# A change to a kernel

A Trainium2 kernel in Tile. Each change is traced through the code before it is run; then its result is given, and at the end why.

## The inputs

From the reference program:

~~~python
kernel_name = 'mk_conv_preact_d4_conv_nchw96_d9a9c3'
~~~

The reference program's inputs, by name, type and shape:

~~~text
x: float32 [4, 96, 128, 128]
L0_conv_in_proj_w: float32 [192, 96]
L0_conv_conv_w: float32 [96, 1, 3, 3]
L0_conv_conv_b: float32 [96]
L0_conv_x_proj_w: float32 [2, 8, 96]
L0_conv_dt_proj_w: float32 [2, 96, 6]
L0_conv_dt_proj_b: float32 [2, 96]
L0_conv_A_logs: float32 [192, 1]
L0_conv_Ds: float32 [192]
L0_conv_out_norm_w: float32 [96]
L0_conv_out_norm_b: float32 [96]
L0_conv_out_proj_w: float32 [96, 96]
L0_conv_scale_w: float32 [1, 96, 1, 1]
L1_conv_conv0_w: float32 [32, 32, 3, 3]
L1_conv_conv0_b: float32 [32]
L1_conv_conv05_w: float32 [64, 64, 1, 1]
L1_conv_conv05_b: float32 [64]
L1_conv_conv1_w: float32 [64, 64, 1, 1]
L1_conv_conv1_b: float32 [64]
L1_conv_conv2_w: float32 [96, 96, 3, 3]
L1_conv_conv2_b: float32 [96]
L1_conv_alpha_w1: float32 [8, 32]
L1_conv_alpha_b1: float32 [8]
L1_conv_alpha_w2: float32 [1, 8]
L1_conv_alpha_b2: float32 [1]
L1_conv_gfreq_w1: float32 [8, 32]
L1_conv_gfreq_b1: float32 [8]
L1_conv_gfreq_w2: float32 [128, 8]
L1_conv_gfreq_b2: float32 [128]
L1_conv_gsp_w1: float32 [8, 32]
L1_conv_gsp_b1: float32 [8]
L1_conv_gsp_w2: float32 [64, 8]
L1_conv_gsp_b2: float32 [64]
L1_conv_gfft_w1: float32 [8, 32]
L1_conv_gfft_b1: float32 [8]
L1_conv_gfft_w2: float32 [128, 8]
L1_conv_gfft_b2: float32 [128]
L2_conv_weight: float32 [96, 96, 3, 3]
L2_conv_bias: float32 [96]
L2_conv_offset_w: float32 [18, 96, 3, 3]
L2_conv_offset_b: float32 [18]
L2_conv_mask_w: float32 [9, 96, 3, 3]
L2_conv_mask_b: float32 [9]
L3_conv_ln_w: float32 [96]
L3_conv_ln_b: float32 [96]
L3_conv_in_w: float32 [4, 384, 96]
L3_conv_conv_w: float32 [4, 192, 4]
L3_conv_conv_b: float32 [4, 192]
L3_conv_xp_w: float32 [4, 38, 192]
L3_conv_dt_w: float32 [4, 192, 6]
L3_conv_dt_b: float32 [4, 192]
L3_conv_A_log: float32 [4, 192, 16]
L3_conv_Dp: float32 [4, 192]
L3_conv_out_w: float32 [4, 96, 192]
~~~

## The kernel

This version passes the check below. Parts that the changes do not touch are left out, as marked.

~~~python
from contextlib import ExitStack
from types import SimpleNamespace
import numpy as np
import concourse.bass as bass
import concourse.tile as tile
from concourse import mybir
from concourse._compat import with_exitstack
F32 = mybir.dt.float32
F32R = mybir.dt.float32r
I32 = mybir.dt.int32
AF = mybir.ActivationFunctionType
ALU = mybir.AluOpType
AX = mybir.AxisListType
PSUM = bass.MemoryType.PSUM
DRAM = bass.MemoryType.DRAM
C, H, W = 96, 128, 128
L = H * W
CH = 512
NCH = L // CH
PAD = 4
HW = 64
LQ = HW * HW
DS = 16
R6 = 6
NG = 12
MAGIC = 12582912.0
EXP_LN = "natural_log_exp_and_others"
def lanes(ap, n):
    return ap.unsqueeze(2).to_broadcast([ap.shape[0], ap.shape[1], n])
def image(ap):
    return ap.rearrange("c (h w) -> c h w", w=W)
class Net:
    def __init__(self, tc, a):
        self.tc, self.nc, self.a = tc, tc.nc, a
    def load(self, pool, src, shape, name, bufs=None):
        t = pool.tile(shape, F32, name=name, tag=name, bufs=bufs)
        self.nc.sync.dma_start(out=t, in_=src)
        return t
    def constants(self, pool):
        a = self.a
        self.ident = self.load(pool, a["k_ident"], [128, 128], "ident")
        self.gavg = self.load(pool, a["k_gavg"], [C, C], "gavg")
        self.cavg = self.load(pool, a["k_cavg"], [C, C], "cavg")
        self.ones = self.load(pool, a["k_ones"], [C, C], "ones")
        self.eps = pool.tile([128, 1], F32, name="eps")
        self.nc.vector.memset(self.eps, 1e-5)
    def stats_tile(self, pool):
        return pool.tile([C, NCH, 6], F32, name="stats", tag="stats", bufs=2)
    def group_norm(self, stats, pool, psum, tag):
        nc = self.nc
        mv = pool.tile([C, 2], F32, name="gn_mv", tag="gn_mv", bufs=2)
        nc.vector.bn_aggr(mv, stats.rearrange("c n s -> c (n s)"))
        pg = psum.tile([C, CH], F32, name="gn_p", tag=tag)
        nc.tensor.matmul(out=pg[:, 0:1], lhsT=self.gavg, rhs=mv[:, 0:1], start=True, stop=True)
        d = pool.tile([C, 4], F32, name="gn_d", tag="gn_d", bufs=2)
# ... lines 56 to 59 left out
        pv = psum.tile([C, CH], F32, name="gn_p", tag=tag)
        nc.tensor.matmul(out=pv[:, 0:1], lhsT=self.gavg, rhs=d[:, 3:4], start=True, stop=True)
        s = pool.tile([C, 4], F32, name="gn_s", tag="gn_s", bufs=2)
        nc.scalar.activation(s[:, 2:3], pv[:, 0:1], AF.Sqrt, bias=self.eps[:C], scale=1.0)
        nc.vector.reciprocal(s[:, 0:1], s[:, 2:3])
        nc.vector.tensor_mul(s[:, 3:4], d[:, 0:1], s[:, 0:1])
        nc.vector.tensor_scalar_mul(s[:, 1:2], s[:, 3:4], -1.0)
        return s[:, 0:1], s[:, 1:2], mv[:, 0:1]
    def normalise(self, dst, src, scale, shift):
        nc = self.nc
        step = 2048
        for i in range(L // step):
            s = slice(i * step, (i + 1) * step)
            if i % 2:
                nc.scalar.activation(dst[:, s], src[:, s], AF.Identity, bias=shift, scale=scale)
            else:
                nc.vector.tensor_scalar(dst[:, s], src[:, s], scale, shift, ALU.mult, ALU.add)
    def conv9(self, ps, wt, src, r0, nr=CH // W):
        p3 = ps.rearrange("m (r w) -> m r w", w=W)
        taps = [(0, 0)] + [(y, x) for y in (-1, 0, 1) for x in (-1, 0, 1) if (y, x) != (0, 0)]
        for n, (y, x) in enumerate(taps):
            ra, rb = max(r0, -y), min(r0 + nr, H - y)
            ca, cb = max(0, -x), min(W, W - x)
            self.nc.tensor.matmul(
                out=p3[:, ra - r0 : rb - r0, ca:cb],
# ... lines 85 to 88 left out
            )
    def softplus(self, out, tmp, ps, bias):
        nc = self.nc
        nc.scalar.activation(tmp, ps, AF.Abs, bias=bias, scale=1.0)
        nc.scalar.activation(tmp, tmp, AF.Exp, scale=-1.0)
        nc.scalar.activation(tmp, tmp, AF.Ln, bias=1.0, scale=1.0)
        nc.vector.tensor_scalar(out, ps, bias, 0.0, ALU.add, ALU.max)
        nc.gpsimd.tensor_tensor(out, out, tmp, ALU.add)
    def channel_norm(self, y, pool, psum, tag):
        nc = self.nc
        pm = psum.tile([C, CH], F32, name="cn_m", tag=tag)
        nc.tensor.matmul(out=pm, lhsT=self.cavg, rhs=y, start=True, stop=True)
        yc = pool.tile([C, CH], F32, name="cn_y", tag="cn_y")
        nc.vector.tensor_tensor(yc, y, pm, ALU.subtract)
        sq = pool.tile([C, CH], F32, name="cn_s", tag="cn_s")
        nc.scalar.activation(sq, yc, AF.Square)
        pv = psum.tile([C, CH], F32, name="cn_v", tag=tag)
        nc.tensor.matmul(out=pv, lhsT=self.cavg, rhs=sq, start=True, stop=True)
        nc.scalar.activation(sq, pv, AF.Ln, bias=self.eps[:C], scale=1.0)
        nc.scalar.activation(sq, sq, AF.Exp, scale=-0.5)
        nc.gpsimd.tensor_tensor(yc, yc, sq, ALU.mult)
        return yc
    def new_image(self, pool):
        return pool.tile([C, L + PAD], F32, name="img", tag="img")
    def layer0(self, xin):
        tc, nc, a = self.tc, self.nc, self.a
        xn = self.new_image(self.img)
        sz_d = self.dram.tile([C, L], F32, name="sz_d", tag="sz_d")
# ... lines 117 to 122 left out
        with ExitStack() as es:
            scratch = es.enter_context(tc.tile_pool(name="l0x", bufs=1))
            wp = es.enter_context(tc.tile_pool(name="l0w", bufs=1))
            ps = es.enter_context(tc.tile_pool(name="l0p", bufs=2, space=PSUM))
# ... lines 127 to 131 left out
            xpd = wp.tile([R6, 2, C], F32, name="l0_xpd")
            nc.sync.dma_start(out=xpd, in_=a["L0_conv_x_proj_w"][:, 0:R6, :].rearrange("k r c -> r k c"))
            wc = wp.tile([C, 9, C], F32, name="l0_wc")
# ... lines 135 to 138 left out
            negA = wp.tile([C, 2], F32, name="l0_A")
            nc.scalar.activation(negA, v[:, 3:5], AF.Exp)
            nc.vector.tensor_scalar_mul(negA, negA, -1.0)
            dsum = wp.tile([C, 1], F32, name="l0_D")
            nc.vector.tensor_add(dsum, v[:, 5:6], v[:, 6:7])
            wd = wp.tile([C, 2, C], F32, name="l0_wd")
            wbc = wp.tile([C, 4, C], F32, name="l0_wbc")
            for k in range(2):
                pw = ps.tile([C, CH], F32, name="l0_pw", tag="a")
# ... lines 148 to 157 left out
            with tc.tile_pool(name="l0a", bufs=2) as wa:
                for g in range(8):
                    sz = wa.tile([C, 4, CH], F32, name="l0_sz", tag="sz")
                    for j in range(4):
                        t = 4 * g + j
                        s = slice(t * CH, (t + 1) * CH)
                        pc = ps.tile([C, CH], F32, name="l0_pc", tag="a")
                        self.conv9(pc, wc, xn3, 4 * t)
                        nc.scalar.activation(u[:, s], pc, AF.Silu, bias=v[:, 0:1], scale=1.0)
                        pz = ps.tile([C, CH], F32, name="l0_pz", tag="b")
# ... lines 168 to 174 left out
            with tc.tile_pool(name="l0b", bufs=2) as wb:
                nc.scalar.preload_act_table_set(EXP_LN)
                for k in range(2):
                    prev = None
                    for n in range(NCH):
# ... lines 180 to 182 left out
                        pd = ps.tile([C, CH], F32, name="l0_pd", tag="a")
                        nc.tensor.matmul(out=pd, lhsT=wd[:, k, :], rhs=uc, start=True, stop=True)
                        pB = ps.tile([C, CH], F32, name="l0_pB", tag="b")
                        nc.tensor.matmul(out=pB, lhsT=wbc[:, 2 * k, :], rhs=uc, start=True, stop=True)
                        pC = ps.tile([C, CH], F32, name="l0_pC", tag="c")
                        nc.tensor.matmul(out=pC, lhsT=wbc[:, 2 * k + 1, :], rhs=uc, start=True, stop=True)
                        dl = wb.tile([C, CH], F32, name="l0_dl", tag="dl")
                        tmp = wb.tile([C, CH], F32, name="l0_tmp", tag="tmp")
                        self.softplus(dl, tmp, pd, v[:, 1 + k : 2 + k])
                        dA = wb.tile([C, CH], F32, name="l0_dA", tag="dA")
                        nc.scalar.activation(dA, dl, AF.Exp, scale=negA[:, k : k + 1])
                        du = wb.tile([C, CH], F32, name="l0_du", tag="du")
                        nc.gpsimd.tensor_tensor(du, dl, uc, ALU.mult)
                        nc.vector.tensor_tensor(du, du, pB, ALU.mult)
                        h = wb.tile([C, CH], F32, name="l0_h", tag="h")
# ... lines 198 to 208 left out
                        prev = wb.tile([C, 1], F32, name="l0_e", tag="edge")
# ... lines 210 to 222 left out
                        po = ps.tile([C, CH], F32, name="l0_po", tag="a")
# ... lines 224 to 227 left out
    def layer1(self, x, stats):
        tc, nc, a = self.tc, self.nc, self.a
        mix_d = [self.dram.tile([4, 32, L], F32, name=f"mix{i}", tag=f"mix{i}") for i in range(2)]
        cat_d = self.dram.tile([C, L], F32, name="cat_d", tag="cat_d")
        st1 = self.stats_tile(self.small)
        with ExitStack() as es:
            scratch = es.enter_context(tc.tile_pool(name="l1x", bufs=1))
            wp = es.enter_context(tc.tile_pool(name="l1w", bufs=1))
            w0 = self.load(wp, a["l1_c0T"], [32, 9, 32], "l1_c0")
            wmix = wp.tile([C, 128], F32, name="l1_mix")
# ... lines 238 to 241 left out
            mixb = wp.tile([128, 128], F32, name="l1_mixb")
# ... lines 243 to 247 left out
            ab2 = wp.tile([128, 1], F32, name="l1_ab2")
# ... lines 249 to 254 left out
            g1 = wp.tile([128, 256], F32, name="l1_g1")
            g2 = wp.tile([128, 256], F32, name="l1_g2")
            xn = self.new_image(scratch)
            with tc.tile_pool(name="l1p", bufs=2, space=PSUM) as ps, tc.tile_pool(
                name="l1a", bufs=2
            ) as wa:
                scale, shift, mean = self.group_norm(stats, self.small, ps, "a")
                self.normalise(xn, x, scale, shift)
                gap = wp.tile([C, 1], F32, name="l1_gap")
                nc.vector.tensor_scalar(gap, mean, scale, shift, ALU.mult, ALU.add)
                def hidden(p0, c0, j):
                    ph = ps.tile([128, CH], F32, name="l1_ph", tag="a")
                    nc.tensor.matmul(
                        out=ph[:8, 0:1], lhsT=m1[p0 : p0 + 32, c0 : c0 + 8], rhs=gap[p0 : p0 + 32, :],
                        start=True, stop=True,
                    )
                    hd = wp.tile([8, 1], F32, name=f"l1_h{j}")
                    nc.scalar.activation(hd, ph[:8, 0:1], AF.Relu, bias=b1[:, j : j + 1], scale=1.0)
                    return hd
                def gates(p0, j, o2, n):
                    hd = hidden(p0, 0, j)
                    pg = ps.tile([128, CH], F32, name="l1_pg", tag="a")
                    nc.tensor.matmul(out=pg[:1, :n], lhsT=hd, rhs=m2[:, o2 : o2 + n], start=True, stop=True)
                    row = wp.tile([1, n], F32, name=f"l1_row{j}")
                    nc.vector.tensor_tensor(row, pg[:1, :n], b2[:, o2 : o2 + n], ALU.add)
                    return row
                row = gates(0, 0, 0, 64)
                pq = ps.tile([128, CH], F32, name="l1_pq", tag="b")
                nc.tensor.matmul(out=pq[:32, :32], lhsT=row[:, 32:64], rhs=row[:, 0:32], start=True, stop=True)
                gt = wp.tile([C, 128], F32, name="l1_gt")
# ... lines 285 to 288 left out
                for j, p0 in ((1, 32), (2, 64)):
                    row = gates(p0, j, 64 + 128 * (j - 1), 128)
                    pq = ps.tile([128, CH], F32, name="l1_pq", tag="b")
# ... lines 292 to 303 left out
                hb = wp.tile([8, 128], F32, name="l1_hb")
                nc.vector.tensor_copy(hb, hd.to_broadcast([8, 128]))
                pa = ps.tile([128, CH], F32, name="l1_pa", tag="a")
                nc.tensor.matmul(out=pa[:, 0:1], lhsT=hb, rhs=m2[:, 320:321], start=True, stop=True)
                ph = wp.tile([128, 6], F32, name="l1_phase")
# ... lines 309 to 312 left out
                rn = wp.tile([128, 2], F32, name="l1_rn")
# ... lines 314 to 320 left out
                ev = wp.tile([128, 2, 128], F32, name="l1_ev")
                for j in range(2):
                    nc.vector.tensor_scalar_mul(ev[:, j, :], evec, ph[:, 4 + j : 5 + j])
                pG = ps.tile([128, CH], F32, name="l1_pG", tag="b")
# ... lines 325 to 330 left out
                for g in range(8):
                    cols = slice(g * 2048, (g + 1) * 2048)
                    for i, p0 in enumerate((32, 64)):
                        mx = wa.tile([128, 4, CH], F32, name="l1_mx", tag=f"mx{i}")
                        for j in range(4):
                            t = 4 * g + j
                            pm = ps.tile([128, CH], F32, name="l1_pm", tag="a")
# ... lines 338 to 349 left out
                    c0 = wa.tile([32, 4, CH], F32, name="l1_c0o", tag="c0")
                    for j in range(4):
                        t = 4 * g + j
                        pc = ps.tile([128, CH], F32, name="l1_pc", tag="b")
# ... lines 354 to 360 left out
            with tc.tile_pool(name="l1q", bufs=2, space=PSUM) as ps, tc.tile_pool(
# ... lines 362 to 372 left out
            with tc.tile_pool(name="l1r", bufs=4, space=PSUM) as ps:
                for t in range(NCH):
                    s = slice(t * CH, (t + 1) * CH)
                    pc = ps.tile([C, CH], F32, name="l1_p2", tag="a")
# ... lines 377 to 382 left out
    def spectra(self, mix, dst, real, rs, fd, bias, ps, wt):
# ... lines 384 to 388 left out
        NB = 4
        for ob in range(32 // NB):
            im = wt.tile([128, 4, NB, W], F32, name="sp_in", tag="in")
            for q in range(4):
                nc.sync.dma_start(out=im[:, q], in_=m4[:, q, ob * NB : (ob + 1) * NB, :])
            res = wt.tile([128, NB, W], F32, name="sp_out", tag="out")
            for n in range(NB):
                o = ob * NB + n
                pA = ps.tile([128, 2, 256], F32, name="sp_a", tag="a")
# ... lines 398 to 400 left out
                tA = wt.tile([128, 2, 256], F32, name="sp_ta", tag="ta")
                nc.vector.tensor_copy(tA, pA)
                pB = ps.tile([128, 2, 256], F32, name="sp_b", tag="b")
# ... lines 404 to 410 left out
                tB = wt.tile([128, 2, 128], F32, name="sp_tb", tag="tb")
# ... lines 412 to 416 left out
                pC = ps.tile([128, CH], F32, name="sp_c", tag="c")
                nc.tensor.matmul(out=pC[:nk, :256], lhsT=tB[:, 0, :nk], rhs=r1, start=True, stop=False)
                nc.tensor.matmul(out=pC[:nk, :256], lhsT=tB[:, 1, :nk], rhs=r2, start=False, stop=True)
                tC = wt.tile([128, 256], F32, name="sp_tc", tag="tc")
                nc.vector.tensor_copy(tC[:nk, :], pC[:nk, :256])
                pD = ps.tile([128, CH], F32, name="sp_d", tag="d")
# ... lines 423 to 429 left out
                else:
                    nc.tensor.matmul(out=pD[:, :256], lhsT=tC[:, 0:128], rhs=r1, start=True, stop=False)
                    nc.tensor.matmul(out=pD[:, :256], lhsT=tC[:, 128:256], rhs=r2, start=False, stop=True)
                    sq = wt.tile([128, 256], F32, name="sp_sq", tag="sq")
# ... lines 434 to 437 left out
    def layer2(self, x, stats):
        tc, nc, a = self.tc, self.nc, self.a
        quad_d = self.dram.tile([(H - 1) * W, 4 * C], F32, name="quad_d", tag="quad_d")
        x_d = self.dram.tile([C, L], F32, name="x_d", tag="x_d")
        st1 = self.stats_tile(self.small)
        RB = 32
        K9 = RB * 9
        with ExitStack() as es:
            wp = es.enter_context(tc.tile_pool(name="l2w", bufs=1))
# ... lines 447 to 451 left out
            by = wp.tile([128, H * 9], F32, name="l2_by")
            nc.sync.dma_start(out=by, in_=a["k_by"].partition_broadcast(128))
            idx = wp.tile([128, H * 9], I32, name="l2_idx")
            w4 = wp.tile([128, H * 9, 4], F32, name="l2_w4")
            with tc.tile_pool(name="l2p", bufs=2, space=PSUM) as ps, tc.tile_pool(
                name="l2a", bufs=1
            ) as wa:
# ... lines 459 to 462 left out
                GR = 4
                q4 = quad_d.rearrange("(y x) e -> x y e", x=W)
                for y0 in range(0, H - 1, GR):
                    nr = min(GR, H - 1 - y0)
                    qt = wa.tile([128, GR, 4 * C], F32, name="l2_qt", tag="qt", bufs=2)
                    for r in range(nr + 1):
                        pt = ps.tile([128, 2, C], F32, name="l2_pt", tag="b")
# ... lines 470 to 479 left out
                for blk in range(H // RB):
                    off = wa.tile([128, RB, 41], F32, name="l2_off", tag="off")
                    for t in range(RB // 4):
                        r0 = blk * RB + 4 * t
                        po = ps.tile([128, CH], F32, name="l2_po", tag="a")
                        self.conv9(po[:41, :], woff, xn3, r0)
                        ot = wa.tile([41, CH], F32, name="l2_ot", tag="ot", bufs=2)
# ... lines 487 to 492 left out
                        pt = ps.tile([128, 4, 41], F32, name="l2_pu", tag="c")
# ... lines 494 to 500 left out
                    for ax in range(2):
                        def tmp(nm):
                            return wa.tile([128, K9], F32, name=f"l2_{nm}{ax}", tag=f"{nm}{ax}")
# ... lines 504 to 534 left out
            with tc.tile_pool(name="l2q", bufs=2, space=PSUM) as ps, tc.tile_pool(
                name="l2b", bufs=2
            ) as wb:
                for g in range(H // 4):
                    sT = wb.tile([C, 9, 4, W], F32, name="l2_sT", tag="sT", bufs=2)
                    for r in range(4):
                        row = 4 * g + r
                        gt = wb.tile([128, 9, 4 * C], F32, name="l2_g", tag="g", bufs=3)
# ... lines 543 to 556 left out
                        sm = wb.tile([128, 9, C], F32, name="l2_sm", tag="sm")
                        nc.vector.tensor_tensor(sm, gt[:, :, 0:C], gt[:, :, C : 2 * C], ALU.add)
                        for kb in range(3):
                            pt = ps.tile([C, 3, W], F32, name="l2_pt2", tag="t")
# ... lines 561 to 564 left out
                    pc = ps.tile([C, CH], F32, name="l2_pc", tag="o")
# ... lines 566 to 574 left out
    def layer3_head(self, x, stats):
        tc, nc = self.tc, self.nc
        m_d = self.dram.tile([C, L], F32, name="m_d", tag="m_d")
        with tc.tile_pool(name="l3hp", bufs=2, space=PSUM) as ps, tc.tile_pool(
            name="l3h", bufs=1
        ) as wh:
# ... lines 581 to 584 left out
            cc = wh.tile([C, C], F32, name="l3_cc", tag="cc")
            nc.vector.tensor_copy(cc, xn[:, mid : mid + 1].to_broadcast([C, C]))
            cs = wh.tile([C, 2], F32, name="l3_cs", tag="cs")
            nc.scalar.activation(cs[:, 0:1], xn[:, mid : mid + 1], AF.Square)
            pn = ps.tile([C, CH], F32, name="l3_pn", tag="a")
            nc.tensor.matmul(out=pn[:, 0:1], lhsT=self.ones, rhs=cs[:, 0:1], start=True, stop=True)
            nc.scalar.activation(cs[:, 1:2], pn[:, 0:1], AF.Sqrt)
            for g in range(8):
                for j in range(4):
                    t = 4 * g + j
                    s = slice(t * CH, (t + 1) * CH)
                    sq = wh.tile([C, CH], F32, name="l3_sq", tag="sq", bufs=2)
                    nc.scalar.activation(sq, xn[:, s], AF.Square)
                    pn = ps.tile([C, CH], F32, name="l3_pn", tag="a")
                    nc.tensor.matmul(out=pn, lhsT=self.ones, rhs=sq, start=True, stop=True)
                    pd = ps.tile([C, CH], F32, name="l3_pd", tag="b")
                    nc.tensor.matmul(out=pd, lhsT=cc, rhs=xn[:, s], start=True, stop=True)
                    nc.scalar.activation(sq, pn, AF.Sqrt)
                    nc.vector.tensor_scalar(sq, sq, cs[:, 1:2], 1e-6, ALU.mult, ALU.add)
                    nc.vector.tensor_scalar_mul(sq, sq, 0.7)
                    nc.vector.tensor_tensor(sq, pd, sq, ALU.is_ge)
                    nc.gpsimd.tensor_tensor(xn[:, s], xn[:, s], sq, ALU.mult)
                c = slice(g * 2048, (g + 1) * 2048)
                nc.sync.dma_start(out=m_d[:, c], in_=xn[:, c])
        return m_d
    def transform2(self, src, mat, ps, wt, done):
        nc = self.nc
        s3 = src.rearrange("c (h w) -> h c w", w=W)
        for cb in range(C // 4):
            cs = slice(4 * cb, 4 * cb + 4)
            xt = wt.tile([128, 4, W], F32, name="t2_in", tag="in", bufs=3)
            nc.sync.dma_start(out=xt, in_=s3[:, cs, :])
            p1 = ps.tile([128, 4, 128], F32, name="t2_p1", tag="a")
            for j in range(4):
                nc.tensor.matmul(out=p1[:, j, :], lhsT=xt[:, j, :], rhs=mat, start=True, stop=True)
            t1 = wt.tile([128, 4, 128], F32, name="t2_t1", tag="mid")
            nc.scalar.copy(t1, p1)
            p2 = ps.tile([128, 4, 128], F32, name="t2_p2", tag="b")
            for j in range(4):
                nc.tensor.matmul(out=p2[:, j, :], lhsT=t1[:, j, :], rhs=mat, start=True, stop=True)
            done(cs, p2)
    def layer3(self, m_d, x_d, out):
        tc, nc, a = self.tc, self.nc, self.a
        xd_d = self.dram.tile([C, L], F32, name="xd_d", tag="xd_d")
        yd_d = self.dram.tile([C, L], F32, name="yd_d", tag="yd_d")
        with ExitStack() as es:
            wp = es.enter_context(tc.tile_pool(name="l3w", bufs=1))
            dct = self.load(wp, a["k_dct"], [128, 128], "k_dct")
            dctT = self.load(wp, a["k_dctT"], [128, 128], "k_dctT")
            self.pick2 = wp.tile([128, 32, 2, 64], F32R, name="pick2")
            for q in range(2):
                nc.vector.tensor_tensor(
                    self.pick2[:, :, q, :],
                    lanes(self.ident[:, 32 * q : 32 * q + 32], 64),
                    lanes(self.ident[:, 64 + 32 * q : 96 + 32 * q], 64),
                    ALU.add,
                )
            with tc.tile_pool(name="l3dp", bufs=2, space=PSUM) as ps, tc.tile_pool(
                name="l3d", bufs=2
            ) as wt:
                def put(cs, p2):
                    o = wt.tile([128, 4, W], F32, name="l3_xo", tag="out")
                    nc.vector.tensor_copy(o, p2)
                    nc.gpsimd.dma_start(
                        out=xd_d.rearrange("c (h w) -> h c w", w=W)[:, cs, :], in_=o
                    )
                self.transform2(m_d, dctT, ps, wt, put)
            with tc.tile_pool(name="l3q", bufs=2) as wq, tc.tile_pool(
                name="l3p", bufs=2, space=PSUM
            ) as ps, tc.tile_pool(name="l3b", bufs=2) as wb:
                self.lnv = self.load(wq, a["l3_ln"], [C, 2], "l3_ln", 1)
                nc.scalar.preload_act_table_set(EXP_LN)
                tiles = [(qh, t) for qh in range(2) for t in range(LQ // CH)]
                parts = [SimpleNamespace(xd_d=xd_d, yd_d=yd_d) for _ in tiles]
                heads = [self.pair_head(at, T, wq, wb, ps) for at, T in zip(tiles, parts)]
                for _ in heads[0]:
                    pass
                for i, at in enumerate(tiles):
                    ahead = heads[i + 1] if i + 1 < len(tiles) else iter(())
                    self.pair_scans(at, parts[i], wb, ps, ahead)
            with tc.tile_pool(name="l3ip", bufs=2, space=PSUM) as ps, tc.tile_pool(
                name="l3i", bufs=2
            ) as wt:
                x3 = x_d.rearrange("c (h w) -> h c w", w=W)
                o3 = out.rearrange("c (h w) -> h c w", w=W)
                def put_out(cs, p2):
                    xr = wt.tile([128, 4, W], F32, name="l3_xr", tag="res", bufs=3)
                    nc.sync.dma_start(out=xr, in_=x3[:, cs, :])
                    nc.vector.tensor_tensor(xr, xr, p2, ALU.add)
                    nc.gpsimd.dma_start(out=o3[:, cs, :], in_=xr)
                self.transform2(yd_d, dct, ps, wt, put_out)
    PARTS = (
        ((0, 0, 128, 0),),
# ... lines 678 to 680 left out
    def inner_parts(self, j):
        for q, p, n, ch in self.PARTS[j]:
            while n:
                m, c = divmod(ch, C)
                k = min(n, C - c)
                yield q, p, k, m, c
                p, n, ch = p + k, n - k, ch + k
    def scan_constants(self, pool):
        nc, a = self.nc, self.a
        self.al = pool.tile([128, 2, 3, DS], F32, name="l3_al")
        self.vec = pool.tile([128, 2, 3, 3], F32, name="l3_vec")
        for qh in range(2):
            for j in range(3):
                for q, p, n, m, c in self.inner_parts(j):
                    nc.sync.dma_start(
                        out=self.vec[p : p + n, qh, j, :], in_=a["l3_vec"][c : c + n, 2 * qh + q, m, :]
                    )
                    for i in range(0, n, 8):
                        g = (m * C + c + i) // 8
                        nc.sync.dma_start(
                            out=self.al[p + i : p + i + 8, qh, j, :],
                            in_=a["l3_Alog"][2 * qh + q][:, g].rearrange("(e s) -> e s", s=DS),
                        )
        al = self.al.rearrange("p h j s -> p (h j s)")
        nc.scalar.activation(al, al, AF.Exp)
        nc.vector.tensor_scalar_mul(al, al, -1.0)
        self.pick = pool.tile([128, 64], F32R, name="pick")
        nc.vector.tensor_tensor(self.pick, self.ident[:, 0:64], self.ident[:, 64:128], ALU.add)
    def picked(self, j, n, s):
        r = n * DS + s
        if j == 1:
            return self.pick2[:, r].rearrange("k q c -> k (q c)")
        r += 32 * (j // 2)
        return self.pick[:, r : r + 1].to_broadcast([128, 128])
    def pair_weights(self, qh, wq):
        nc, a = self.nc, self.a
        win = wq.tile([C, 2, 4 * C], F32, name="l3_win", tag="win")
        wc = wq.tile([C, 2, 4, 2 * C], F32, name="l3_wc", tag="wc")
        xp = wq.tile([128, 3, 38], F32, name="l3_xp", tag="xp")
        wo = wq.tile([128, 3, C], F32, name="l3_wo", tag="wo")
        wdt = wq.tile([2 * R6, 3, 128], F32, name="l3_wdt", tag="wdt")
        nc.gpsimd.memset(wdt, 0.0)
        for q in range(2):
            nc.sync.dma_start(out=win[:, q, :], in_=a["l3_winT"][2 * qh + q])
            nc.sync.dma_start(
                out=wc[:, q], in_=a["l3_cwT"][2 * qh + q].unsqueeze(0).to_broadcast([C, 4, 2 * C])
            )
        for j in range(3):
            for q, p, n, m, c in self.inner_parts(j):
                nc.sync.dma_start(out=xp[p : p + n, j, :], in_=a["l3_xpT"][2 * qh + q][c : c + n, m, :])
                nc.sync.dma_start(out=wo[p : p + n, j, :], in_=a["l3_woT"][2 * qh + q][c : c + n, m, :])
            for q, p, n, ch in self.PARTS[j]:
                nc.sync.dma_start(
                    out=wdt[R6 * q : R6 * q + R6, j, p : p + n], in_=a["l3_dtT"][2 * qh + q][:, ch : ch + n]
                )
        for q in range(2):
            nc.vector.tensor_tensor(
                wc[:, q], wc[:, q], win[:, q, 0 : 2 * C].unsqueeze(1).to_broadcast([C, 4, 2 * C]), ALU.mult
            )
        wbc = wq.tile([128, 3, 2, 2, 32], F32, name="l3_wbc", tag="wbc")
        wxd = wq.tile([128, 3, 2, R6], F32, name="l3_wxd", tag="wxd")
        wD = wq.tile([128, 3, 128], F32, name="l3_wD", tag="wD")
        nc.gpsimd.memset(wbc, 0.0)
        nc.gpsimd.memset(wxd, 0.0)
        for j in range(3):
            for q, p, n, _ in self.PARTS[j]:
                nc.vector.tensor_copy(
                    wbc[p : p + n, j, :, q, :],
                    xp[p : p + n, j, R6:].unsqueeze(1).to_broadcast([n, 2, 32]),
                )
                nc.vector.tensor_copy(wxd[p : p + n, j, q, :], xp[p : p + n, j, 0:R6])
            nc.vector.tensor_scalar_mul(wD[:, j, :], self.ident, self.vec[:, qh, j, 2:3])
        return win, wc, wbc, wxd, wdt, wD, wo
    def pair_head(self, at, T, wq, wb, ps):
        tc, nc = self.tc, self.nc
        qh, t = at
        lnv = self.lnv
        if t == 0:
            self.wts = self.pair_weights(qh, wq)
            self.last = None
        T.wts = win, wc, wbc, wxd, wdt, wD, wo = self.wts
        T.px = slice(qh * HW * W + t * 2 * CH, qh * HW * W + (t + 1) * 2 * CH)
        xc = T.xc = wb.tile([C, 2 * CH], F32, name="l3_xc", tag="xc", bufs=3)
        nc.sync.dma_start(out=xc, in_=T.xd_d[:, T.px])
        xq = wb.tile([C, 2, CH + 3], F32, name="l3_xq", tag="xq")
        if self.last is None:
            nc.vector.memset(xq[:, :, 0:3], 0.0)
        else:
            nc.vector.tensor_copy(xq[:, :, 0:3], self.last[:, :, CH : CH + 3])
        self.last = xq
        for i in range(2):
            n = self.channel_norm(xc[:, i * CH : (i + 1) * CH], wb, ps, "a")
            for q in range(2):
                nc.vector.tensor_scalar(
                    xq[:, q, 3 + 256 * i : 3 + 256 * (i + 1)].rearrange("c (r w) -> c r w", w=HW),
                    n.rearrange("c (r w) -> c r w", w=W)[:, :, q * HW : (q + 1) * HW],
                    lnv[:, 0:1], lnv[:, 1:2], ALU.mult, ALU.add,
                )
            yield
        us = T.us = wb.tile([128, 6, CH], F32, name="l3_us", tag="us")
        for j in range(3):
            pu = ps.tile([128, CH], F32, name="l3_pu", tag="a")
            for q, p, n, ch in self.PARTS[j]:
                for k in range(4):
                    nc.tensor.matmul(
                        out=pu[p : p + n, :], lhsT=wc[:, q, k, ch : ch + n],
                        rhs=xq[:, q, k : k + CH], start=k == 0, stop=k == 3,
                    )
            nc.scalar.activation(
                us[:, j, :], pu, AF.Identity, bias=self.vec[:, qh, j, 0:1], scale=1.0
            )
            pz = ps.tile([128, CH], F32, name="l3_pz", tag="a")
            for q, p, n, ch in self.PARTS[j]:
                nc.tensor.matmul(
                    out=pz[p : p + n, :], lhsT=win[:, q, 2 * C + ch : 2 * C + ch + n],
                    rhs=xq[:, q, 3 : 3 + CH], start=True, stop=True,
                )
            nc.scalar.copy(us[:, 3 + j, :], pz)
            yield
        flat = us.rearrange("p j f -> p (j f)")
        silu = nc.scalar.activation(flat, flat, AF.Silu)
        with tc.issue_after(silu.ins), tc.high_priority():
            nc.scalar.preload_act_table_set(EXP_LN)
        yield
        pt = ps.tile([128, CH], F32, name="l3_pt", tag="a")
        for j in range(3):
            nc.tensor.matmul(
                out=pt[: 2 * R6, :], lhsT=wxd[:, j].rearrange("p q r -> p (q r)"), rhs=us[:, j, :],
                start=j == 0, stop=j == 2,
            )
        dt = wb.tile([2 * R6, CH], F32, name="l3_dt", tag="dt")
        nc.scalar.copy(dt, pt[: 2 * R6, :])
        pb = ps.tile([128, CH], F32, name="l3_pb", tag="a")
        for j in range(3):
            nc.tensor.matmul(
                out=pb, lhsT=wbc[:, j].rearrange("p d q r -> p (d q r)"), rhs=us[:, j, :],
                start=j == 0, stop=j == 2,
            )
        bc = T.bc = wb.tile([128, CH], F32R, name="l3_bc", tag="bc")
        nc.scalar.copy(bc, pb)
        nc.vector.tensor_tensor(
            bc[64:128, :], pb[64:128, :], bc[64:128, :].bitcast(F32), ALU.subtract
        )
        yield
        dl = T.dl = wb.tile([128, 3, CH], F32, name="l3_dl", tag="dl")
        du = T.du = wb.tile([128, 3, CH], F32, name="l3_du", tag="du")
        for j in range(3):
            pd = ps.tile([128, CH], F32, name="l3_pd", tag="a")
            nc.tensor.matmul(out=pd, lhsT=wdt[:, j, :], rhs=dt, start=True, stop=True)
            self.softplus(dl[:, j, :], du[:, j, :], pd, self.vec[:, qh, j, 1:2])
            nc.gpsimd.tensor_tensor(du[:, j, :], dl[:, j, :], us[:, j, :], ALU.mult)
            yield
    def pair_scans(self, at, T, wb, ps, ahead):
        nc = self.nc
        qh, t = at
        win, wc, wbc, wxd, wdt, wD, wo = T.wts
        us, bc, dl, du, xc = T.us, T.bc, T.dl, T.du, T.xc
        if t == 0:
            self.carry = wb.tile([128, 3, DS], F32, name="l3_carry", tag="carry")
            nc.vector.memset(self.carry, 0.0)
        cin = self.carry
        carry = self.carry = wb.tile([128, 3, DS], F32, name="l3_carry", tag="carry")
        yz = wb.tile([128, 3, CH], F32, name="l3_yz", tag="yz")
        NS = 4
        for j in range(3):
            py = ps.tile([128, CH], F32, name="l3_py", tag="y", bufs=1)
            nc.tensor.matmul(out=py, lhsT=wD[:, j, :], rhs=us[:, j, :], start=True, stop=False)
            for s0 in range(0, DS, NS):
                h = wb.tile([128, NS, CH], F32, name="l3_h", tag="h", bufs=3)
                for s in range(s0, s0 + NS):
                    pB = ps.tile([128, CH], F32, name="l3_pB", tag="B", bufs=2)
                    nc.tensor.matmul(out=pB, lhsT=self.picked(j, 0, s), rhs=bc, start=True, stop=True)
                    pC = ps.tile([128, CH], F32, name="l3_pC", tag="C", bufs=1)
                    nc.tensor.matmul(out=pC, lhsT=self.picked(j, 1, s), rhs=bc, start=True, stop=True)
                    dA = ps.tile([128, CH], F32, name="l3_dA", tag="dA", bufs=2)
                    nc.scalar.activation(dA, dl[:, j, :], AF.Exp, scale=self.al[:, qh, j, s : s + 1])
                    cs = wb.tile([128, CH], F32, name="l3_cs", tag="cs", bufs=3)
                    nc.scalar.copy(cs, pC)
                    dB = wb.tile([128, CH], F32, name="l3_dB", tag="dB", bufs=3)
                    nc.vector.tensor_tensor(dB, du[:, j, :], pB, ALU.mult)
                    hs = h[:, s - s0, :]
                    nc.vector.tensor_tensor_scan(hs, dA, dB, cin[:, j, s : s + 1], ALU.mult, ALU.add)
                    hc = wb.tile([128, CH], F32, name="l3_hc", tag="hc", bufs=3)
                    nc.gpsimd.tensor_tensor(hc, hs, cs, ALU.mult)
                    nc.tensor.matmul(out=py, lhsT=self.ident, rhs=hc, start=False, stop=s == DS - 1)
                nc.scalar.copy(carry[:, j, s0 : s0 + NS].unsqueeze(2), h[:, :, CH - 1 : CH])
                next(ahead, None)
            nc.vector.tensor_tensor(yz[:, j, :], us[:, 3 + j, :], py, ALU.mult)
        x3 = xc.rearrange("c (h w) -> c h w", w=W)
        for q in range(2):
            po = ps.tile([128, CH], F32, name="l3_po", tag="a")
            mine = [(j, p, n) for j in range(3) for g, p, n, _ in self.PARTS[j] if g == q]
            for i, (j, p, n) in enumerate(mine):
                nc.tensor.matmul(
                    out=po[:C, :], lhsT=wo[p : p + n, j, :], rhs=yz[p : p + n, j, :],
                    start=i == 0, stop=i == 1,
                )
            dst = x3[:, :, q * HW : (q + 1) * HW]
            nc.vector.tensor_tensor(
                dst, dst, po[:C, :].rearrange("c (h w) -> c h w", w=HW), ALU.add
            )
        nc.sync.dma_start(out=T.yd_d[:, T.px], in_=xc)
        for _ in ahead:
            pass
@with_exitstack
def kernel_body(ctx: ExitStack, tc: tile.TileContext, a: dict, out: bass.AP):
    net = Net(tc, a)
    x_all = a["x"].rearrange("b c h w -> b c (h w)")
    o_all = out.rearrange("b c h w -> b c (h w)")
    const = ctx.enter_context(tc.tile_pool(name="const", bufs=1))
    net.small = ctx.enter_context(tc.tile_pool(name="small", bufs=1))
    net.dram = ctx.enter_context(tc.tile_pool(name="dram", bufs=2, space=DRAM))
    net.constants(const)
    net.scan_constants(const)
    for b in range(x_all.shape[0]):
        with tc.tile_pool(name="imgs", bufs=1) as net.img:
            x, st = net.layer0(x_all[b])
            st = net.layer1(x, st)
            st, x_d = net.layer2(x, st)
            m_d = net.layer3_head(x, st)
        net.layer3(m_d, x_d, o_all[b])
def eigenvectors(N):
    s = np.zeros(N, dtype=np.float64)
    s[1] = 1.0
    s[N - 1] = 1.0
    idx = (np.arange(N)[:, None] - np.arange(N)[None, :]) % N
    S = s[idx] + np.diag(np.fft.fft(s).real)
    r = N // 2
    even = 1 - N % 2
    P = np.zeros((N, N))
# ... lines 911 to 920 left out
    CS = P @ S @ P.T
# ... lines 922 to 928 left out
    E = np.zeros((N, N + 1))
    SS2 = np.hstack([SS2, np.zeros((N, 1))])
    E[:, 0 : N + 1 : 2] = SC2
    E[:, 1:N:2] = SS2
    return np.delete(E, N - 1, axis=1).astype(np.float32)
def shape_constants():
    f = np.float32
# ... lines 936 to 951 left out
    M = np.cos(np.pi * (2 * n[None, :] + 1) * n[:, None] / 256) * np.sqrt(2.0 / 128)
# ... lines 953 to 965 left out
def laid_out(i):
    f = np.float32
    T = np.transpose
# ... lines 969 to 1000 left out
    for at, s in ((0, 0), (9, 1)):
# ... lines 1002 to 1020 left out
def build(nc, arrays, shape):
    aps = {
        n: nc.dram_tensor(f"in_{n}", v.shape, mybir.dt.from_np(v.dtype), kind="ExternalInput").ap()
        for n, v in arrays.items()
    }
    out = nc.dram_tensor("out_0_dram", shape, F32, kind="ExternalOutput").ap()
    with tile.TileContext(nc) as tc:
        kernel_body(tc, aps, out)
def kernel(**inputs):
    import concourse.bacc as _bacc
    from concourse.bass_utils import run_bass_kernel_spmd as _run
    arrays = {**laid_out({k: np.asarray(v) for k, v in inputs.items()}), **shape_constants()}
    arrays = {k: np.ascontiguousarray(v) for k, v in arrays.items()}
    nc = _bacc.Bacc("TRN2", target_bir_lowering=False, num_devices=1)
    build(nc, arrays, inputs["x"].shape)
    r = _run(nc, [{f"in_{n}": v for n, v in arrays.items()}], core_ids=[0])
    return r.results[0]["out_0_dram"]
~~~

## The check

Each version is built for the chip and then run in the instruction-level simulator with its race detector on. The run must end, and the outputs must be finite and agree with the reference within bounds. A version can fail by a data race, a semaphore race, a deadlock, NaN or inf, wrong values, a read of memory that it has not written, or a refusal by the build. The simulator fills memory that was never written with NaN and refuses most reads of bytes that still belong to an earlier tile. Tile gives a tile its slot at its first write; tiles of one tag take their slots in the order in which the code first writes them, while other ready work may be reordered; a deadlock over slots is found when the kernel is built. The race detector takes semaphore waits and drains, with what follows from them, as order. Queue order serves between TensorE's matmuls and transposes, except in the row-tile case below; on another engine it does not order a compute instruction's write after an earlier compute instruction's read, whatever the distance. It also counts as data races, when nothing orders them, two engines on one PSUM bank and 32-partition quadrant, reads included; two matmuls from different row tiles of one tiling mode into one bank and quadrant; and two Pool instructions in which different Q7 cores both read or both write the same 16 partitions, the cores being counted from each operand's start partition. A wait on an engine's compute instruction covers its earlier compute instructions. Most reads of SBUF or PSUM bytes last written under another tensor's name are refused, padding included.

## Change 1, to the kernel above

~~~diff
--- before.py
+++ after.py
@@ -29,6 +29,27 @@
     return ap.unsqueeze(2).to_broadcast([ap.shape[0], ap.shape[1], n])
 def image(ap):
     return ap.rearrange("c (h w) -> c h w", w=W)
+class InOrder:
+    def __init__(self, tc, engine):
+        self.tc, self.engine, self.last = tc, engine, None
+    def __getattr__(self, name):
+        op = getattr(self.engine, name)
+        def issue(*args, **kw):
+            ins = op(*args, **kw).ins
+            if self.last is not None:
+                self.tc.add_manual_dep(
+                    ins, self.last.name,
+                    mybir.DependencyInfo(mybir.DependencyClass.NoSync, mybir.DependencyReason.DATA),
+                    reason="program order",
+                )
+            self.last = ins
+        return issue
+class InOrderEngines:
+    def __init__(self, tc):
+        nc = tc.nc
+        self.sync = nc.sync
+        self.tensor, self.vector = InOrder(tc, nc.tensor), InOrder(tc, nc.vector)
+        self.scalar, self.gpsimd = InOrder(tc, nc.scalar), InOrder(tc, nc.gpsimd)
 class Net:
     def __init__(self, tc, a):
         self.tc, self.nc, self.a = tc, tc.nc, a
@@ -654,14 +675,9 @@
             ) as ps, tc.tile_pool(name="l3b", bufs=2) as wb:
                 self.lnv = self.load(wq, a["l3_ln"], [C, 2], "l3_ln", 1)
                 nc.scalar.preload_act_table_set(EXP_LN)
-                tiles = [(qh, t) for qh in range(2) for t in range(LQ // CH)]
-                parts = [SimpleNamespace(xd_d=xd_d, yd_d=yd_d) for _ in tiles]
-                heads = [self.pair_head(at, T, wq, wb, ps) for at, T in zip(tiles, parts)]
-                for _ in heads[0]:
-                    pass
-                for i, at in enumerate(tiles):
-                    ahead = heads[i + 1] if i + 1 < len(tiles) else iter(())
-                    self.pair_scans(at, parts[i], wb, ps, ahead)
+                self.nc = InOrderEngines(tc)
+                self.pair_scans(xd_d, yd_d, wq, wb, ps)
+                self.nc = nc
             with tc.tile_pool(name="l3ip", bufs=2, space=PSUM) as ps, tc.tile_pool(
                 name="l3i", bufs=2
             ) as wt:
@@ -752,7 +768,7 @@
             nc.vector.tensor_scalar_mul(wD[:, j, :], self.ident, self.vec[:, qh, j, 2:3])
         return win, wc, wbc, wxd, wdt, wD, wo
     def pair_head(self, at, T, wq, wb, ps):
-        tc, nc = self.tc, self.nc
+        nc = self.nc
         qh, t = at
         lnv = self.lnv
         if t == 0:
@@ -768,15 +784,31 @@
         else:
             nc.vector.tensor_copy(xq[:, :, 0:3], self.last[:, :, CH : CH + 3])
         self.last = xq
+        yield
         for i in range(2):
-            n = self.channel_norm(xc[:, i * CH : (i + 1) * CH], wb, ps, "a")
+            y = xc[:, i * CH : (i + 1) * CH]
+            pm = ps.tile([C, CH], F32, name="cn_m", tag="a")
+            nc.tensor.matmul(out=pm, lhsT=self.cavg, rhs=y, start=True, stop=True)
+            yield
+            yc = wb.tile([C, CH], F32, name="cn_y", tag="cn_y")
+            nc.vector.tensor_tensor(yc, y, pm, ALU.subtract)
+            sq = wb.tile([C, CH], F32, name="cn_s", tag="cn_s")
+            nc.scalar.activation(sq, yc, AF.Square)
+            yield
+            pv = ps.tile([C, CH], F32, name="cn_v", tag="a")
+            nc.tensor.matmul(out=pv, lhsT=self.cavg, rhs=sq, start=True, stop=True)
+            yield
+            nc.scalar.activation(sq, pv, AF.Ln, bias=self.eps[:C], scale=1.0)
+            nc.scalar.activation(sq, sq, AF.Exp, scale=-0.5)
+            nc.gpsimd.tensor_tensor(yc, yc, sq, ALU.mult)
+            yield
             for q in range(2):
                 nc.vector.tensor_scalar(
                     xq[:, q, 3 + 256 * i : 3 + 256 * (i + 1)].rearrange("c (r w) -> c r w", w=HW),
-                    n.rearrange("c (r w) -> c r w", w=W)[:, :, q * HW : (q + 1) * HW],
+                    yc.rearrange("c (r w) -> c r w", w=W)[:, :, q * HW : (q + 1) * HW],
                     lnv[:, 0:1], lnv[:, 1:2], ALU.mult, ALU.add,
                 )
-            yield
+        yield
         us = T.us = wb.tile([128, 6, CH], F32, name="l3_us", tag="us")
         for j in range(3):
             pu = ps.tile([128, CH], F32, name="l3_pu", tag="a")
@@ -786,6 +818,7 @@
                         out=pu[p : p + n, :], lhsT=wc[:, q, k, ch : ch + n],
                         rhs=xq[:, q, k : k + CH], start=k == 0, stop=k == 3,
                     )
+                    yield
             nc.scalar.activation(
                 us[:, j, :], pu, AF.Identity, bias=self.vec[:, qh, j, 0:1], scale=1.0
             )
@@ -795,12 +828,11 @@
                     out=pz[p : p + n, :], lhsT=win[:, q, 2 * C + ch : 2 * C + ch + n],
                     rhs=xq[:, q, 3 : 3 + CH], start=True, stop=True,
                 )
+                yield
             nc.scalar.copy(us[:, 3 + j, :], pz)
-            yield
         flat = us.rearrange("p j f -> p (j f)")
-        silu = nc.scalar.activation(flat, flat, AF.Silu)
-        with tc.issue_after(silu.ins), tc.high_priority():
-            nc.scalar.preload_act_table_set(EXP_LN)
+        nc.scalar.activation(flat, flat, AF.Silu)
+        nc.scalar.preload_act_table_set(EXP_LN)
         yield
         pt = ps.tile([128, CH], F32, name="l3_pt", tag="a")
         for j in range(3):
@@ -808,6 +840,7 @@
                 out=pt[: 2 * R6, :], lhsT=wxd[:, j].rearrange("p q r -> p (q r)"), rhs=us[:, j, :],
                 start=j == 0, stop=j == 2,
             )
+            yield
         dt = wb.tile([2 * R6, CH], F32, name="l3_dt", tag="dt")
         nc.scalar.copy(dt, pt[: 2 * R6, :])
         pb = ps.tile([128, CH], F32, name="l3_pb", tag="a")
@@ -816,72 +849,115 @@
                 out=pb, lhsT=wbc[:, j].rearrange("p d q r -> p (d q r)"), rhs=us[:, j, :],
                 start=j == 0, stop=j == 2,
             )
+            yield
         bc = T.bc = wb.tile([128, CH], F32R, name="l3_bc", tag="bc")
         nc.scalar.copy(bc, pb)
+        yield
         nc.vector.tensor_tensor(
             bc[64:128, :], pb[64:128, :], bc[64:128, :].bitcast(F32), ALU.subtract
         )
-        yield
         dl = T.dl = wb.tile([128, 3, CH], F32, name="l3_dl", tag="dl")
         du = T.du = wb.tile([128, 3, CH], F32, name="l3_du", tag="du")
         for j in range(3):
             pd = ps.tile([128, CH], F32, name="l3_pd", tag="a")
             nc.tensor.matmul(out=pd, lhsT=wdt[:, j, :], rhs=dt, start=True, stop=True)
+            yield
             self.softplus(dl[:, j, :], du[:, j, :], pd, self.vec[:, qh, j, 1:2])
             nc.gpsimd.tensor_tensor(du[:, j, :], dl[:, j, :], us[:, j, :], ALU.mult)
             yield
-    def pair_scans(self, at, T, wb, ps, ahead):
+    def pair_tail(self, T, j, py, wb, ps):
         nc = self.nc
-        qh, t = at
-        win, wc, wbc, wxd, wdt, wD, wo = T.wts
-        us, bc, dl, du, xc = T.us, T.bc, T.dl, T.du, T.xc
-        if t == 0:
-            self.carry = wb.tile([128, 3, DS], F32, name="l3_carry", tag="carry")
-            nc.vector.memset(self.carry, 0.0)
-        cin = self.carry
-        carry = self.carry = wb.tile([128, 3, DS], F32, name="l3_carry", tag="carry")
-        yz = wb.tile([128, 3, CH], F32, name="l3_yz", tag="yz")
-        NS = 4
-        for j in range(3):
-            py = ps.tile([128, CH], F32, name="l3_py", tag="y", bufs=1)
-            nc.tensor.matmul(out=py, lhsT=wD[:, j, :], rhs=us[:, j, :], start=True, stop=False)
-            for s0 in range(0, DS, NS):
-                h = wb.tile([128, NS, CH], F32, name="l3_h", tag="h", bufs=3)
-                for s in range(s0, s0 + NS):
-                    pB = ps.tile([128, CH], F32, name="l3_pB", tag="B", bufs=2)
-                    nc.tensor.matmul(out=pB, lhsT=self.picked(j, 0, s), rhs=bc, start=True, stop=True)
-                    pC = ps.tile([128, CH], F32, name="l3_pC", tag="C", bufs=1)
-                    nc.tensor.matmul(out=pC, lhsT=self.picked(j, 1, s), rhs=bc, start=True, stop=True)
-                    dA = ps.tile([128, CH], F32, name="l3_dA", tag="dA", bufs=2)
-                    nc.scalar.activation(dA, dl[:, j, :], AF.Exp, scale=self.al[:, qh, j, s : s + 1])
-                    cs = wb.tile([128, CH], F32, name="l3_cs", tag="cs", bufs=3)
-                    nc.scalar.copy(cs, pC)
-                    dB = wb.tile([128, CH], F32, name="l3_dB", tag="dB", bufs=3)
-                    nc.vector.tensor_tensor(dB, du[:, j, :], pB, ALU.mult)
-                    hs = h[:, s - s0, :]
-                    nc.vector.tensor_tensor_scan(hs, dA, dB, cin[:, j, s : s + 1], ALU.mult, ALU.add)
-                    hc = wb.tile([128, CH], F32, name="l3_hc", tag="hc", bufs=3)
-                    nc.gpsimd.tensor_tensor(hc, hs, cs, ALU.mult)
-                    nc.tensor.matmul(out=py, lhsT=self.ident, rhs=hc, start=False, stop=s == DS - 1)
-                nc.scalar.copy(carry[:, j, s0 : s0 + NS].unsqueeze(2), h[:, :, CH - 1 : CH])
-                next(ahead, None)
-            nc.vector.tensor_tensor(yz[:, j, :], us[:, 3 + j, :], py, ALU.mult)
-        x3 = xc.rearrange("c (h w) -> c h w", w=W)
+        if j == 0:
+            T.yz = wb.tile([128, 3, CH], F32, name="l3_yz", tag="yz")
+        nc.vector.tensor_tensor(T.yz[:, j, :], T.us[:, 3 + j, :], py, ALU.mult)
+        if j < 2:
+            return
+        wo = T.wts[-1]
+        yield
         for q in range(2):
             po = ps.tile([128, CH], F32, name="l3_po", tag="a")
             mine = [(j, p, n) for j in range(3) for g, p, n, _ in self.PARTS[j] if g == q]
             for i, (j, p, n) in enumerate(mine):
                 nc.tensor.matmul(
-                    out=po[:C, :], lhsT=wo[p : p + n, j, :], rhs=yz[p : p + n, j, :],
+                    out=po[:C, :], lhsT=wo[p : p + n, j, :], rhs=T.yz[p : p + n, j, :],
                     start=i == 0, stop=i == 1,
                 )
-            dst = x3[:, :, q * HW : (q + 1) * HW]
+                yield
+            dst = T.xc.rearrange("c (h w) -> c h w", w=W)[:, :, q * HW : (q + 1) * HW]
             nc.vector.tensor_tensor(
                 dst, dst, po[:C, :].rearrange("c (h w) -> c h w", w=HW), ALU.add
             )
-        nc.sync.dma_start(out=T.yd_d[:, T.px], in_=xc)
-        for _ in ahead:
-            pass
+        nc.sync.dma_start(out=T.yd_d[:, T.px], in_=T.xc)
+    def pair_scans(self, xd_d, yd_d, wq, wb, ps):
+        nc = self.nc
+        NS, LAG = 4, 4
+        tiles = [(qh, t) for qh in range(2) for t in range(LQ // CH)]
+        parts = [SimpleNamespace(xd_d=xd_d, yd_d=yd_d) for _ in tiles]
+        heads = [self.pair_head(at, T, wq, wb, ps) for at, T in zip(tiles, parts)]
+        heads.append(iter(()))
+        states = [(i, j, s) for i in range(len(tiles)) for j in range(3) for s in range(DS)]
+        tails = []
+        live = {}
+        def first(n):
+            i, j, s = states[n]
+            (qh, t), T = tiles[i], parts[i]
+            if j == 0 and s == 0:
+                for _ in heads[i]:
+                    pass
+                if t == 0:
+                    self.carry = wb.tile([128, 3, DS], F32, name="l3_carry", tag="carry")
+                    nc.vector.memset(self.carry, 0.0)
+                T.cin = self.carry
+                T.cout = self.carry = wb.tile([128, 3, DS], F32, name="l3_carry", tag="carry")
+            pB = ps.tile([128, CH], F32, name="l3_pB", tag="B", bufs=2)
+            nc.tensor.matmul(out=pB, lhsT=self.picked(j, 0, s), rhs=T.bc, start=True, stop=True)
+            pC = ps.tile([128, CH], F32, name="l3_pC", tag="C", bufs=1)
+            nc.tensor.matmul(out=pC, lhsT=self.picked(j, 1, s), rhs=T.bc, start=True, stop=True)
+            dA = ps.tile([128, CH], F32, name="l3_dA", tag="dA", bufs=2)
+            nc.scalar.activation(dA, T.dl[:, j, :], AF.Exp, scale=self.al[:, qh, j, s : s + 1])
+            cs = wb.tile([128, CH], F32, name="l3_cs", tag="cs", bufs=3)
+            nc.scalar.copy(cs, pC)
+            dB = wb.tile([128, CH], F32, name="l3_dB", tag="dB", bufs=3)
+            nc.vector.tensor_tensor(dB, T.du[:, j, :], pB, ALU.mult)
+            live[n] = dA, dB, cs
+        def second(n):
+            i, j, s = states[n]
+            T = parts[i]
+            dA, dB, cs = live[n]
+            if s % NS == 0:
+                T.h = wb.tile([128, NS, CH], F32, name="l3_h", tag="h", bufs=3)
+            hs = T.h[:, s % NS, :]
+            nc.vector.tensor_tensor_scan(hs, dA, dB, T.cin[:, j, s : s + 1], ALU.mult, ALU.add)
+            hc = wb.tile([128, CH], F32, name="l3_hc", tag="hc", bufs=LAG + 1)
+            nc.gpsimd.tensor_tensor(hc, hs, cs, ALU.mult)
+            if s % NS == NS - 1:
+                nc.scalar.copy(T.cout[:, j, s + 1 - NS : s + 1].unsqueeze(2), T.h[:, :, CH - 1 : CH])
+            live[n] = hc
+        def third(n):
+            i, j, s = states[n]
+            T = parts[i]
+            hc = live.pop(n)
+            if s == 0:
+                T.py = ps.tile([128, CH], F32, name="l3_py", tag="y", bufs=1)
+                nc.tensor.matmul(out=T.py, lhsT=T.wts[5][:, j, :], rhs=T.us[:, j, :], start=True, stop=False)
+            nc.tensor.matmul(out=T.py, lhsT=self.ident, rhs=hc, start=False, stop=s == DS - 1)
+            if s == DS - 1:
+                tails.append(self.pair_tail(T, j, T.py, wb, ps))
+        for n in range(len(states) + LAG):
+            if n < len(states):
+                first(n)
+            if 1 <= n <= len(states):
+                second(n - 1)
+            if n >= LAG:
+                third(n - LAG)
+            if tails:
+                if next(tails[0], self) is self:
+                    tails.pop(0)
+            else:
+                next(heads[min(n, len(states) - 1) // (3 * DS) + 1], None)
+        for tail in tails:
+            for _ in tail:
+                pass
 @with_exitstack
 def kernel_body(ctx: ExitStack, tc: tile.TileContext, a: dict, out: bass.AP):
     net = Net(tc, a)
~~~

### Trace

1. Hunks, in order.
   - New classes `InOrder` and `InOrderEngines` wrap tensor, vector, scalar and gpsimd. Each instruction gets a NoSync edge from the previous one on its engine; sync is not wrapped.
   - `layer3`: `self.nc` becomes the wrapper around the new `pair_scans(xd_d, yd_d, wq, wb, ps)`.
   - `pair_head`: more yields and an inlined channel norm (tags "a", "cn_y", "cn_s"). `issue_after` and `high_priority` around the table preload are gone.
   - `pair_tail`: new generator with `T.yz` (tag "yz"), `po` (tag "a"), the `dst` addition and the `yd_d` store.
   - `pair_scans`: one flat pipeline over 16 x 3 x 16 = 768 states, in stages `first`, `second` (lag 1) and `third` (lag 4). Tags are B, C, dA, cs, dB, h, hc (now bufs=5), y and carry (bufs=2 from the pool).

2. PSUM count: a 2, B 2, C 1, dA 2, y 1, which is 8 banks. That equals the 8 banks of 2 KiB in the Trainium skill's PSUM page, and `[128, CH]` fp32 fills one bank. It fits.

3. Does the state pipeline block on its PSUM slots?
   - Trip n=0: `first(0)` writes pB0, pC0, dA0, cs0 and dB0.
   - Trip n=1: `first(1)` writes pC1 in the single C slot, whose reader `nc.scalar.copy(cs, pC)` of state 0 was issued in trip 0. Then `second(0)` scans with dA0.
   - Trip n=2: dA2 needs the slot of dA0, and the scan of state 0 was in trip 1. pB2 needs dB0's multiply, from trip 0.
   - These releases all come earlier in the program than the new first writes.

4. Does `hc` at LAG + 1 = 5 suffice? In trip n, `second(n-1)` writes hc(n-1), which reuses hc(n-6). That tile was read by `third(n-6)` in trip n-2. cs and dB have three slots with lag 1. For h, three slots cover groups of four states, and group g+3 starts after the last read of group g. All closed.

5. Is `py`, with one slot, freed before the next accumulation starts? At s=15 `third` appends a tail, and the same trip runs `next(tails[0], self)`, which issues `T.yz[:, j, :]` from py. For j<2 the generator returns and is popped. The next trip's `third` at s=0 starts a new py. The wD matmul has start=True and the rest start=False, so the accumulation group is whole. TensorE queue order covers matmul to matmul.

6. Tails against heads on tag "a". Tile i's last tail starts at n = 48(i+1)+3. Head i+2 has then run three pieces (n = 48(i+1) to +2): xq, pm, then yc and sq. pm's reader is already issued, so no "a" tile is open. The tail makes 1 + 2 + 2 yields plus its end, six trips, and the head pauses meanwhile. Each po is read before the next is needed. No cycle here.

7. Tiles that cross between tiles of work. xc has bufs=3 and live tiles i, i+1 and i+2: enough. us(i+2) is first written after ten yields of its head plus matmul pieces, later than the tail's reads of us(i). xq(i+2) follows the `tensor_copy` from xq(i) in head i+1. dl, du and bc of tile i have their last read in `first(48i+47)`, before tile i+2 writes them. wq needs two sets of weights and has two. These close.

8. Carry, first tile. `first(0)` memsets carry c0. `T.cout` is c1, whose slot is taken at its first write, the scalar copy in `second(3)`. At n=48, `T.cin` becomes c1 and `T.cout` becomes c2. c2's first write is in `second(51)`, trip 52, and needs c0's slot. c0's last read is the scan of state 47, in `second(47)`, trip 48. Ordinary tile changes are safe.

9. Carry, change of qh. Numbering gives cout of tile k as c(k+1), so tile 7 reads cin = c7 and writes cout = c8. Tile 8 is `(1, 0)`, t == 0, state 384.
   - In trip n=384, `first(384)` comes before `second(383)`.
   - `first(384)` issues `nc.vector.memset(self.carry, 0.0)` on a new tile c9 with tag "carry". This first write needs one of the two slots.
   - State 383 is (7, 2, 15). It is not yet issued. `second(383)` will read c7 with `T.cin[:, j, s : s + 1]` in the scan and write c8 with the scalar copy, since 15 % 4 == 3.
   - Both slots are therefore held: c7 until the scan of 383, c8 until the copy of that h, which itself needs the scan.

10. Can the scheduler move the scan of state 383 ahead of the memset? Both are on vector, through the captured wrapper `nc = self.nc`. The edges run memset(c9), then `tensor_tensor(dB, ...)` of state 384, then `tensor_tensor_scan` of state 383. Each carries a manual dependency on its predecessor. So the scan follows the memset, and the memset waits for a slot that only the scan can begin to free. This is a closed cycle. The earlier code issued every scan of tile 7 before that memset, and had no such edge chain.

11. Could a release happen otherwise? c8 is read by nobody after tile 7, because `self.carry` is replaced at t == 0, but its copy is a pending accessor. A release depends on all accessors, so neither slot opens. The cycle exists on any schedule that keeps the manual edges, with batch size irrelevant.

12. Remaining places. Silu to preload is ordered by the scalar edges. The wrapper requires `.ins` on what `preload_act_table_set` returns; the printed lines do not show that object, so nothing is concluded. hc grows by 2 x 2 KiB per partition, and the total cannot be formed from the printed lines. `wo = T.wts[-1]` and `T.wts[5]` = wD match the tuple order.

13. Weighing: PSUM counts, lags and tails all close. The carry memset at tile 8 does not, and it holds on every schedule. Slot cycles are found when the kernel is built, before any simulated value exists. The forecast is a deadlock over the "carry" slots.

Verdict before the run: it deadlocks (chance of passing: 4 in 100).

### Result

The version deadlocked.

~~~text
DeadlockException: Deadlock detected!
Tile l3_xc_22388 (needed by I-22389, InstDMACopy from kernel.py::780) is waiting for a slot of tag 'xc' of pool 'l3b' (bufs=3); all of that tag's slots are held by l3_xc_19882, l3_xc_20746, l3_xc_21568.
Tile l3_carry_21550 (needed by I-21551, InstMemset from kernel.py::38) is waiting for a slot of tag 'carry' of pool 'l3b' (bufs=2); all of that tag's slots are held by l3_carry_19866, l3_carry_20686.
Tile l3_pB_21589 (needed by I-21590, InstMatmult from kernel.py::38) is waiting for a slot of tag 'B' of pool 'l3p' (bufs=2); all of that tag's slots are held by l3_pB_21553, l3_pB_21572.
If the tiles on a line above must be live at the same time, raise bufs= for their tag or give some of them another tag.
  line 1111, in kernel: build(nc, arrays, inputs["x"].shape)
  line 1103, in build: with tile.TileContext(nc) as tc:
~~~

## Trying a fix

Steps 9 and 10 found this: l3_carry_21550 is c9, waiting on I-21551; the holders l3_carry_19866 and l3_carry_20686 are c7 and c8. The xc and B waits follow from it. Moving the carry set-up into `second` puts state 383's scan first, without another slot.

~~~diff
--- before.py
+++ after.py
@@ -905,9 +905,4 @@
                 for _ in heads[i]:
                     pass
-                if t == 0:
-                    self.carry = wb.tile([128, 3, DS], F32, name="l3_carry", tag="carry")
-                    nc.vector.memset(self.carry, 0.0)
-                T.cin = self.carry
-                T.cout = self.carry = wb.tile([128, 3, DS], F32, name="l3_carry", tag="carry")
             pB = ps.tile([128, CH], F32, name="l3_pB", tag="B", bufs=2)
             nc.tensor.matmul(out=pB, lhsT=self.picked(j, 0, s), rhs=T.bc, start=True, stop=True)
@@ -925,4 +920,10 @@
             T = parts[i]
             dA, dB, cs = live[n]
+            if j == 0 and s == 0:
+                if tiles[i][1] == 0:
+                    self.carry = wb.tile([128, 3, DS], F32, name="l3_carry", tag="carry")
+                    nc.vector.memset(self.carry, 0.0)
+                T.cin = self.carry
+                T.cout = self.carry = wb.tile([128, 3, DS], F32, name="l3_carry", tag="carry")
             if s % NS == 0:
                 T.h = wb.tile([128, NS, CH], F32, name="l3_h", tag="h", bufs=3)
~~~

The memset of c9 now falls in `second(384)`, trip 385, after the scan of state 383 in trip 384, so c7's slot can open. c10 is first written in trip 388, after c8's last copy. Only `second` uses the carries, and no space is added. Scheduling had already passed seven ordinary tile changes. A race or another fault hidden until the build ends remains the chief risk. Chance of passing: 84 in 100.

The patched version passed the check.

The pass confirms that the moved set-up ends the cycle, that two carry slots suffice, and that no race or later fault was hidden behind the deadlock; the patched version was not run on a chip. The patch cures the fault and keeps the staged loop and its manual edges. It gives up only issuing the reset ahead of state 383's scan. One wording before the patch is wrong: c9 does not wait on I-21551, which is the memset that needs c9; c9 waits for a slot.

## Why change 1 failed

The rule rests on two facts: a tile takes its slot at its first write, and a release waits for all accessors of the old tile. On an engine pinned to program order, the instruction that ends an old tile's use must not stand behind the first write that needs its slot.

On a chip. The build stops while the instructions are being ordered, so no program exists and nothing reaches a chip.

The trace in hindsight. The forecast before the run was right, and steps 9 to 11 decided it; they hold. Step 12 left open whether `preload_act_table_set` returns something with `.ins`; the failure is raised while leaving the `tile.TileContext` block, after every line was traced, so that doubt is settled. Step 8's claim that ordinary tile changes are safe fits too, since the failing carry is a memset one and the patched version passes with the same two slots. No deciding step rests on left-out lines; step 6's count of two matmuls per `q` depends on `PARTS`, which is partly left out, and is supported by `stop=i == 1`.

To carry over. When a loop is skewed into stages and an engine is pinned to program order, check each first write of a fresh tile, a reset among them: count the older tiles of that tag that still have an accessor later in program order, at the trip where a reset happens and not only at ordinary trips. If they hold all of the tag's slots and each has an accessor that waits, directly or through other instructions, on that first write, the build deadlocks.
